# A change to a kernel

A Trainium2 kernel in Tile for eight cores. Each change is traced through the code before it is run; then its result is given, and at the end why.

## The inputs

From the reference program:

~~~python
kernel_name = 'mk_adaln_d2_jaxref_r8_fe2360'
~~~

The reference program's inputs, by name, type and shape, before any split over the cores:

~~~text
L0_attn_x: bfloat16 [8, 512, 128]
L0_attn_w_qkv: bfloat16 [384, 128]
L0_attn_w_proj: bfloat16 [128, 128]
L0_attn_b_proj: bfloat16 [128]
L0_ffn_gamma: bfloat16 [128]
L0_ffn_beta: bfloat16 [128]
L0_ffn_Wg: bfloat16 [8, 128]
L0_ffn_W1: bfloat16 [8, 128, 512]
L0_ffn_b1: bfloat16 [8, 512]
L0_ffn_W2: bfloat16 [8, 512, 128]
L0_ffn_b2: bfloat16 [8, 128]
L0_c: bfloat16 [8, 128]
L0_wmod: bfloat16 [128, 768]
L1_attn_Wq: bfloat16 [128, 128]
L1_attn_bq: bfloat16 [128]
L1_attn_Wk: bfloat16 [128, 128]
L1_attn_bk: bfloat16 [128]
L1_attn_Wv: bfloat16 [128, 1024]
L1_attn_bv: bfloat16 [1024]
L1_attn_gamma: bfloat16 [128]
L1_attn_beta: bfloat16 [128]
L1_ffn_gate_w: bfloat16 [8, 128]
L1_ffn_expert_w: bfloat16 [8, 128, 128]
L1_c: bfloat16 [8, 128]
L1_wmod: bfloat16 [128, 768]
~~~

## The kernel

This version passes the check below.

~~~python
import concourse.tile as tile
from concourse import mybir
import concourse.bass as bass
F32 = mybir.dt.float32
BF = mybir.dt.bfloat16
U32 = mybir.dt.uint32
A = mybir.AluOpType
AF = mybir.ActivationFunctionType
X = mybir.AxisListType.X
R8 = ("core_a", "core_b", "hbm")
def input_shard_spec():
    return {
        "L0_attn_x": (R8, None, None),
        "L0_c": (R8, None),
        "L1_c": (R8, None),
    }
def kernel(tc, ins, outs):
    nc = tc.nc
    V, S, G, T, Y = nc.vector, nc.scalar, nc.gpsimd, nc.tensor, nc.sync
    import contextlib
    with contextlib.ExitStack() as st:
        sp = st.enter_context(tc.sbuf_pool(name="sb", bufs=1))
        def sb(shape, dt, name):
            return sp.tile(shape, dt, name=name)
        xt = sb([128, 4, 128], BF, "xt")
        Y.dma_start(out=xt[:], in_=ins["L0_attn_x"][0].rearrange("(c p) d -> p c d", p=128))
        cc_ = sb([128, 2], BF, "cc_")
        Y.dma_start(out=cc_[:, 0:1], in_=ins["L0_c"].rearrange("a d -> d a"))
        Y.dma_start(out=cc_[:, 1:2], in_=ins["L1_c"].rearrange("a d -> d a"))
        wmod = sb([128, 2, 768], BF, "wmod")
        S.dma_start(out=wmod[:, 0, :], in_=ins["L0_wmod"][:, :])
        wqkv = sb([128, 3, 128], BF, "wqkv")
        Y.dma_start(out=wqkv[:], in_=ins["L0_attn_w_qkv"].rearrange("(j p) d -> p j d", p=128))
        wpr = sb([128, 128], BF, "wpr")
        Y.dma_start(out=wpr[:], in_=ins["L0_attn_w_proj"][:, :])
        S.dma_start(out=wmod[:, 1, :], in_=ins["L1_wmod"][:, :])
        W1 = sb([128, 8, 512], BF, "W1")
        W2 = sb([128, 8, 4, 128], BF, "W2")
        rows = sb([8, 2, 128], BF, "rows")
        Y.dma_start(out=rows[:, 0, :], in_=ins["L0_ffn_Wg"][:, :])
        Y.dma_start(out=rows[:, 1, :], in_=ins["L1_ffn_gate_w"][:, :])
        b1r = sb([32, 128], BF, "b1r")
        Y.dma_start(out=b1r[:], in_=ins["L0_ffn_b1"].rearrange("e (k f) -> (e k) f", f=128))
        b2r = sb([8, 128], BF, "b2r")
        Y.dma_start(out=b2r[:], in_=ins["L0_ffn_b2"][:, :])
        vecs = sb([8, 128], BF, "vecs")
        for i, n in enumerate(["L0_ffn_gamma", "L0_ffn_beta", "L1_attn_gamma", "L1_attn_beta", "L0_attn_b_proj", "L1_attn_bq", "L1_attn_bk"]):
            G.dma_start(out=vecs[i:i + 1, :], in_=ins[n].rearrange("(a d) -> a d", a=1))
        bpr = sb([1, 128], BF, "bpr")
        G.dma_start(out=bpr[:], in_=ins["L0_attn_b_proj"].rearrange("(a d) -> a d", a=1))
        bvr = sb([1, 1024], BF, "bvr")
        G.dma_start(out=bvr[:], in_=ins["L1_attn_bv"].rearrange("(a d) -> a d", a=1))
        for i in range(4):
            S.dma_start(out=W1[:, 2 * i:2 * i + 2, :], in_=ins["L0_ffn_W1"][2 * i:2 * i + 2].rearrange("e d f -> d e f"))
            Y.dma_start(out=W2[:, 2 * i:2 * i + 2], in_=ins["L0_ffn_W2"][2 * i:2 * i + 2].rearrange("e (k p) d -> p e k d", p=128))
        wq = sb([128, 2, 128], BF, "wq")
        Y.dma_start(out=wq[:, 0, :], in_=ins["L1_attn_Wq"][:, :])
        Y.dma_start(out=wq[:, 1, :], in_=ins["L1_attn_Wk"][:, :])
        wv = sb([128, 1024], BF, "wv")
        S.dma_start(out=wv[:], in_=ins["L1_attn_Wv"][:, :])
        ew = sb([128, 8, 128], BF, "ew")
        S.dma_start(out=ew[:], in_=ins["L1_ffn_expert_w"].rearrange("e f h -> f e h"))
        ident = sb([128, 128], BF, "ident")
        V.memset(ident[:], 0.0)
        G.affine_select(out=ident[:], in_=ident[:], pattern=[[-1, 128]], compare_op=A.not_equal, fill=1.0, base=0, channel_multiplier=1)
        mask = sb([128, 128], BF, "mask")
        V.memset(mask[:], 1.0)
        G.affine_select(out=mask[:].rearrange("p (b e) -> p b e", e=8), in_=mask[:].rearrange("p (b e) -> p b e", e=8), pattern=[[-8, 16], [0, 8]], compare_op=A.is_ge, fill=0.0, base=0, channel_multiplier=1)
        G.affine_select(out=mask[:].rearrange("p (b e) -> p b e", e=8), in_=mask[:].rearrange("p (b e) -> p b e", e=8), pattern=[[8, 16], [0, 8]], compare_op=A.is_ge, fill=0.0, base=7, channel_multiplier=-1)
        eps = sb([128, 2], F32, "eps")
        V.memset(eps[:, 0:1], 1e-5)
        V.memset(eps[:, 1:2], 1e-6)
        ones = sb([1, 128], BF, "ones")
        V.memset(ones[:], 1.0)
        iota8 = sb([128, 8], F32, "iota8")
        G.iota(iota8[:], pattern=[[1, 8]], base=0, channel_multiplier=0, allow_small_or_imprecise_dtypes=True)
        with contextlib.ExitStack() as ph:
            pp = ph.enter_context(tc.psum_pool(name="ps", bufs=1))
            def psb(name="b1", shape=(128, 512), dt=F32, bufs=4):
                return pp.tile(list(shape), dt, name=name, tag=name, bufs=bufs)
            def pst(shape, dt):
                return pp.tile(list(shape), dt, name="pt", tag="pt", bufs=2)
            sc = sb([128, 2], F32, "sc")
            S.activation(out=sc[:], in_=cc_[:], func=AF.Exp, scale=-1.0)
            V.tensor_scalar_add(sc[:], sc[:], 1.0)
            V.reciprocal(out=sc[:], in_=sc[:])
            sil = sb([128, 2], F32, "sil")
            V.tensor_tensor(out=sil[:], in0=sc[:], in1=cc_[:], op=A.mult)
            silh = sb([128, 2, 2], BF, "silh")
            V.tensor_copy(out=silh[:, :, 0], in_=sil[:])
            V.tensor_tensor(out=silh[:, :, 1], in0=sil[:], in1=silh[:, :, 0], op=A.subtract)
            mp = pst([128, 12, 2], F32)
            for l in range(2):
                for j in range(6):
                    T.matmul(mp[:, l * 6 + j, :], lhsT=wmod[:, l, j * 128:(j + 1) * 128], rhs=silh[:, l, :], start=True, stop=True)
            mod = sb([128, 2, 6], F32, "mod")
            V.tensor_reduce(out=mod[:].rearrange("p l j -> p (l j)"), in_=mp[:], axis=X, op=A.add)
            modp = sb([128, 2, 2], F32, "modp")
            V.tensor_scalar_add(modp[:], mod[:, :, 1::3], 1.0)
            sg = sb([128, 2, 2], F32, "sg")
            V.tensor_scalar(out=sg[:], in0=mod[:, :, 2::3], scalar1=0.0, scalar2=2.0, op0=A.is_ge, op1=A.mult)
            mg = sb([128, 2, 2], F32, "mg")
            V.scalar_tensor_tensor(out=mg[:], in0=mod[:, :, 2::3], scalar=-1.0, in1=mod[:, :, 2::3], op0=A.mult, op1=A.max)
            V.tensor_scalar_max(mg[:], mg[:], 0.25)
            gg = sb([128, 2, 2], BF, "gg")
            V.scalar_tensor_tensor(out=gg[:], in0=sg[:], scalar=-1.0, in1=mg[:], op0=A.add, op1=A.mult)
            modb = sb([128, 2, 6], BF, "modb")
            V.tensor_copy(out=modb[:], in_=mod[:])
            rb = sb([128, 2, 4, 128], F32, "rb")
            for l in range(2):
                pr = psb()
                srcs = [modb[:, l, 4 - 3 * l:5 - 3 * l], modb[:, l, 3 - 3 * l:4 - 3 * l], gg[:, l, 0:1], gg[:, l, 1:2]]
                for i, s in enumerate(srcs):
                    T.matmul(pr[:, i * 128:(i + 1) * 128], lhsT=s.to_broadcast([128, 128]), rhs=ident[:], start=True, stop=True)
                V.tensor_scalar_add(rb[:, l, 0, :], pr[:, 0:128], 1.0)
                S.copy(out=rb[:, l, 1:4, :], in_=pr[:, 128:512].rearrange("p (a b) -> p a b", a=3))
            wT = sb([128, 4, 128], BF, "wT")
            pw = pst([128, 4, 128], BF)
            for j in range(3):
                T.transpose(out=pw[:, j, :], in_=wqkv[:, j, :], identity=ident[:])
            T.transpose(out=pw[:, 3, :], in_=wpr[:], identity=ident[:])
            V.tensor_copy(out=wT[:, 0:3, :], in_=pw[:, 0:3, :])
            V.tensor_tensor(out=wT[:, 3, :], in0=pw[:, 3, :], in1=rb[:, 0, 2, :], op=A.mult)
            bpg = sb([1, 128], BF, "bpg")
            V.tensor_tensor(out=bpg[:], in0=bpr[:], in1=rb[0:1, 0, 2, :], op=A.mult)
            psm = pst([128, 64], BF)
            T.transpose(out=psm[:, 0:8], in_=rows[:, 0, :], identity=ident[0:8, 0:8])
            T.transpose(out=psm[:, 8:16], in_=rows[:, 1, :], identity=ident[0:8, 0:8])
            T.transpose(out=psm[:, 16:48], in_=b1r[:], identity=ident[0:32, 0:32])
            T.transpose(out=psm[:, 48:55], in_=vecs[0:7, :], identity=ident[0:7, 0:7])
            gwT = sb([128, 2, 8], BF, "gwT")
            V.tensor_copy(out=gwT[:], in_=psm[:, 0:16].rearrange("p (a b) -> p a b", a=2))
            cols = sb([128, 40], F32, "cols")
            V.tensor_copy(out=cols[:, 0:36], in_=psm[:, 16:52])
            def rstd_of(mv, name):
                r = sb([128, 4], F32, name)
                S.activation(out=r[:], in_=mv[:, :, 1], func=AF.Ln, bias=eps[:, 0:1])
                S.activation(out=r[:], in_=r[:], func=AF.Exp, scale=-0.5)
                return r
            def stats(src, name):
                s6 = sb([128, 4, 6], F32, name + "s")
                mv = sb([128, 4, 2], F32, name + "m")
                for c in range(4):
                    V.bn_stats(out=s6[:, c, :], in_=src[:, c, :])
                for c in range(4):
                    V.bn_aggr(out=mv[:, c, :], in_=s6[:, c, :])
                return mv, rstd_of(mv, name + "r")
            def norm(dst, src, mv, r):
                for c in range(4):
                    V.tensor_scalar(out=dst[:, c, :], in0=src[:, c, :], scalar1=mv[:, c, 0:1], scalar2=r[:, c:c + 1], op0=A.subtract, op1=A.mult)
            def toT(dst, src, scale, bias):
                p = pst([128, 512], BF)
                for c in range(4):
                    T.transpose(out=p[:, c * 128:(c + 1) * 128], in_=src[:, c, :], identity=ident[:])
                V.tensor_scalar(out=dst[:], in0=p[:], scalar1=scale, scalar2=bias, op0=A.mult, op1=A.add)
            mv, r = stats(xt, "l0")
            xh = sb([128, 4, 128], BF, "xh")
            norm(xh, xt, mv, r)
            hT = sb([128, 512], BF, "hT")
            toT(hT, xh, modp[:, 0, 0:1], mod[:, 0, 0:1])
            pq = psb()
            T.matmul(pq[:], lhsT=wT[:, 0, :], rhs=hT[:], start=True, stop=True)
            pk = psb()
            pv = psb()
            for c in range(4):
                T.matmul(pk[:, c * 128:(c + 1) * 128], lhsT=hT[:, c * 128:(c + 1) * 128], rhs=wT[:, 1, :], start=True, stop=True)
                T.matmul(pv[:, c * 128:(c + 1) * 128], lhsT=hT[:, c * 128:(c + 1) * 128], rhs=wT[:, 2, :], start=True, stop=True)
            def elu1(ps, name):
                e = sb([128, 512], BF, name + "e")
                S.activation(out=e[:], in_=ps[:], func=AF.Exp)
                V.tensor_scalar_min(e[:], e[:], 1.0)
                o = sb([128, 512], BF, name)
                V.scalar_tensor_tensor(out=o[:], in0=ps[:], scalar=1.0, in1=e[:], op0=A.add, op1=A.max)
                return o
            kf = elu1(pk, "kf")
            va = sb([128, 4, 129], BF, "va")
            V.memset(va[:, :, 128:129], 1.0)
            S.copy(out=va[:, :, 0:128], in_=pv[:].rearrange("p (c d) -> p c d", c=4))
            pkv = pst([128, 129], F32)
            for c in range(4):
                T.matmul(pkv[:], lhsT=kf[:, c * 128:(c + 1) * 128], rhs=va[:, c, :], start=(c == 0), stop=(c == 3))
            qf = elu1(pq, "qf")
            kvs = sb([128, 2, 128], BF, "kvs")
            V.tensor_tensor(out=kvs[:, 0, :], in0=pkv[:, 0:128], in1=mask[:], op=A.mult)
            ks = sb([128, 1], F32, "ks")
            V.tensor_copy(out=ks[:], in_=pkv[:, 128:129])
            V.tensor_scalar(out=kvs[:, 1, :], in0=mask[:], scalar1=ks[:], scalar2=None, op0=A.mult)
            pnum = psb()
            pden = psb()
            T.matmul(pden[:], lhsT=kvs[:, 1, :], rhs=qf[:], start=True, stop=True)
            T.matmul(pnum[:], lhsT=kvs[:, 0, :], rhs=qf[:], start=True, stop=True)
            z = sb([128, 512], F32, "z")
            S.activation(out=z[:], in_=pden[:], func=AF.Ln, bias=eps[:, 1:2])
            S.activation(out=z[:], in_=z[:], func=AF.Exp, scale=-1.0)
            oT = sb([128, 512], BF, "oT")
            V.tensor_tensor(out=oT[:], in0=pnum[:], in1=z[:], op=A.mult)
            px = psb()
            for c in range(4):
                T.matmul(px[:, c * 128:(c + 1) * 128], lhsT=oT[:, c * 128:(c + 1) * 128], rhs=wT[:, 3, :], start=True, stop=False)
                T.matmul(px[:, c * 128:(c + 1) * 128], lhsT=ones[:], rhs=bpg[:], start=False, stop=True)
            x1 = sb([128, 4, 128], F32, "x1")
            V.tensor_tensor(out=x1[:], in0=px[:].rearrange("p (c d) -> p c d", c=4), in1=xt[:], op=A.add)
            def adaln(x_, l, nm):
                mv, r = stats(x_, nm + "a")
                xh_ = sb([128, 4, 128], F32, nm + "xh")
                norm(xh_, x_, mv, r)
                h = sb([128, 4, 128], F32, nm + "h")
                V.tensor_tensor(out=h[:], in0=xh_[:], in1=rb[:, l, 0:1, :].to_broadcast([128, 4, 128]), op=A.mult)
                V.tensor_tensor(out=h[:], in0=h[:], in1=rb[:, l, 1:2, :].to_broadcast([128, 4, 128]), op=A.add)
                mv, r = stats(h, nm + "b")
                n = sb([128, 4, 128], BF, nm + "n")
                norm(n, h, mv, r)
                return h, n
            h, n = adaln(x1, 0, "f0")
            xnT = sb([128, 512], BF, "xnT")
            toT(xnT, n, cols[:, 32:33], cols[:, 33:34])
            acc = sb([128, 4, 128], F32, "acc")
            G.tensor_tensor(out=acc[:], in0=h[:], in1=rb[:, 0, 3:4, :].to_broadcast([128, 4, 128]), op=A.mult)
            G.tensor_tensor(out=acc[:], in0=acc[:], in1=x1[:], op=A.add)
            for e in range(8):
                G.tensor_tensor(out=W2[:, e], in0=W2[:, e], in1=rb[:, 0, 3:4, :].to_broadcast([128, 4, 128]), op=A.mult)
            V.tensor_tensor(out=b2r[:], in0=b2r[:], in1=rb[0:8, 0, 3, :], op=A.mult)
            pl = pst([128, 4, 8], F32)
            for c in range(4):
                T.matmul(pl[:, c, :], lhsT=xnT[:, c * 128:(c + 1) * 128], rhs=gwT[:, 0, :], start=True, stop=True)
            lg = sb([128, 4, 8], F32, "lg")
            V.tensor_copy(out=lg[:], in_=pl[:])
            m8 = sb([128, 4, 8], F32, "m8")
            sel = sb([128, 4, 8], F32, "sel")
            top2 = sb([128, 4, 8], F32, "top2")
            for c in range(4):
                V.max(out=m8[:, c, :], in_=lg[:, c, :])
            V.tensor_copy(out=top2[:], in_=m8[:, :, 0:1].to_broadcast([128, 4, 8]))
            V.tensor_copy(out=top2[:, :, 1:2], in_=m8[:, :, 1:2])
            V.tensor_tensor(out=lg[:], in0=lg[:], in1=m8[:, :, 0:1].to_broadcast([128, 4, 8]), op=A.subtract)
            V.tensor_tensor(out=m8[:], in0=m8[:], in1=top2[:, :, 0:1].to_broadcast([128, 4, 8]), op=A.subtract)
            ex = sb([128, 4, 8], F32, "ex")
            S.activation(out=ex[:], in_=lg[:], func=AF.Exp)
            V.tensor_tensor(out=sel[:], in0=lg[:], in1=m8[:, :, 1:2].to_broadcast([128, 4, 8]), op=A.is_ge)
            zz = sb([128, 4], F32, "zz")
            V.tensor_reduce(out=zz[:], in_=ex[:], axis=X, op=A.add)
            gts = sb([128, 4, 8], F32, "gts")
            V.tensor_tensor(out=gts[:], in0=ex[:], in1=sel[:], op=A.mult)
            dn = sb([128, 4], F32, "dn")
            V.tensor_reduce(out=dn[:], in_=gts[:], axis=X, op=A.add)
            V.scalar_tensor_tensor(out=dn[:], in0=zz[:], scalar=1e-9, in1=dn[:], op0=A.mult, op1=A.add)
            V.reciprocal(out=dn[:], in_=dn[:])
            V.tensor_tensor(out=gts[:], in0=gts[:], in1=dn[:].unsqueeze(2).to_broadcast([128, 4, 8]), op=A.mult)
            gtb = sb([128, 4, 8], BF, "gtb")
            V.tensor_copy(out=gtb[:], in_=gts[:])
            pg = pst([8, 512], BF)
            for c in range(4):
                T.transpose(out=pg[:, c * 128:(c + 1) * 128], in_=gtb[:, c, :], identity=ident[:])
            gT = sb([8, 512], BF, "gT")
            V.tensor_copy(out=gT[:], in_=pg[:])
            pb = psb("y", bufs=2)
            for c in range(4):
                T.matmul(pb[:, c * 128:(c + 1) * 128], lhsT=gT[:, c * 128:(c + 1) * 128], rhs=b2r[:], start=True, stop=True)
            V.tensor_tensor(out=acc[:], in0=pb[:].rearrange("p (c d) -> p c d", c=4), in1=acc[:], op=A.add)
            hid = {}
            hp = ph.enter_context(tc.sbuf_pool(name="hid", bufs=3))
            def up(e):
                t = hp.tile([128, 4, 512], BF, name="hidt")
                for k in range(4):
                    p = psb()
                    T.matmul(p[:], lhsT=W1[:, e, k * 128:(k + 1) * 128], rhs=xnT[:], start=True, stop=True)
                    S.activation(out=t[:, k, :], in_=p[:], func=AF.Gelu_apprx_tanh, bias=cols[:, e * 4 + k:e * 4 + k + 1])
                hid[e] = t
            def down(e):
                t = hid[e]
                p = psb("y", bufs=2)
                for c in range(4):
                    for k in range(4):
                        T.matmul(p[:, c * 128:(c + 1) * 128], lhsT=t[:, k, c * 128:(c + 1) * 128], rhs=W2[:, e, k, :], start=(k == 0), stop=(k == 3))
                for c in range(4):
                    V.scalar_tensor_tensor(out=acc[:, c, :], in0=p[:, c * 128:(c + 1) * 128], scalar=gts[:, c, e:e + 1], in1=acc[:, c, :], op0=A.mult, op1=A.add)
            up(0)
            for e in range(1, 8):
                up(e)
                down(e - 1)
            down(7)
            x2 = acc
            wqp = sb([128, 2, 8, 32], BF, "wqp")
            V.memset(wqp[:], 0.0)
            for w in range(2):
                G.tensor_copy(out=wqp[:, w, :, 0:16], in_=wq[:, w, :].rearrange("p (h k) -> p h k", h=8))
            brow = sb([1, 2, 8, 32], BF, "brow")
            V.memset(brow[:], 0.0)
            V.memset(brow[:, 1, :, 16:17], 1.0)
            bqk = sb([1, 2, 128], BF, "bqk")
            G.dma_start(out=bqk[:, 0, :], in_=ins["L1_attn_bq"].rearrange("(a d) -> a d", a=1))
            G.dma_start(out=bqk[:, 1, :], in_=ins["L1_attn_bk"].rearrange("(a d) -> a d", a=1))
            for w in range(2):
                V.tensor_copy(out=brow[:, w, :, 0:16], in_=bqk[:, w, :].rearrange("p (h k) -> p h k", h=8))
            pbc = pst([128, 4], F32)
            for w in range(2):
                for g in range(2):
                    T.matmul(pbc[:, w * 2 + g:w * 2 + g + 1], lhsT=brow[:, w, 4 * g:4 * g + 4, :].rearrange("p a b -> p (a b)"), rhs=ones[0:1, 0:1], start=True, stop=True)
            bcol = sb([128, 4], F32, "bcol")
            V.tensor_copy(out=bcol[:], in_=pbc[:])
            V.tensor_scalar(out=bcol[:, 0:2], in0=bcol[:, 0:2], scalar1=0.25, scalar2=None, op0=A.mult)
            wvs = sb([128, 128], BF, "wvs")
            bvs = sb([1, 128], BF, "bvs")
            with nc.allow_low_precision(reason="weights are bf16"):
                V.tensor_reduce(out=wvs[:], in_=wv[:].rearrange("p (a b) -> p a b", b=8), axis=X, op=A.add)
                V.tensor_reduce(out=bvs[:], in_=bvr[:].rearrange("p (a b) -> p a b", b=8), axis=X, op=A.add)
            ewT = sb([128, 8, 128], BF, "ewT")
            for hh in range(2):
                p = pst([128, 4, 128], BF)
                for e in range(4):
                    T.transpose(out=p[:, e, :], in_=ew[:, hh * 4 + e, :], identity=ident[:])
                V.tensor_tensor(out=ewT[:, hh * 4:hh * 4 + 4, :], in0=p[:], in1=ident[:].unsqueeze(1).to_broadcast([128, 4, 128]), op=A.add)
                G.tensor_tensor(out=ewT[:, hh * 4:hh * 4 + 4, :], in0=ewT[:, hh * 4:hh * 4 + 4, :], in1=rb[:, 1, 3:4, :].to_broadcast([128, 4, 128]), op=A.mult)
            _, n1 = adaln(x2, 1, "l1")
            nT = sb([128, 512], BF, "nT")
            toT(nT, n1, cols[:, 34:35], cols[:, 35:36])
            qk = sb([128, 4, 512], BF, "qk")
            for w in range(2):
                for g in range(2):
                    p = psb()
                    T.matmul(p[:], lhsT=wqp[:, w, 4 * g:4 * g + 4, :].rearrange("p a b -> p (a b)"), rhs=nT[:], start=True, stop=True)
                    V.tensor_scalar(out=qk[:, w * 2 + g, :], in0=p[:], scalar1=0.25 if w == 0 else 1.0, scalar2=bcol[:, w * 2 + g:w * 2 + g + 1], op0=A.mult, op1=A.add)
            vp = sb([128, 4, 8, 32], BF, "vp")
            V.memset(vp[:, :, :, 16:32], 0.0)
            V.memset(vp[:, :, :, 16:17], 1.0)
            pvv = psb()
            for c in range(4):
                T.matmul(pvv[:, c * 128:(c + 1) * 128], lhsT=nT[:, c * 128:(c + 1) * 128], rhs=wvs[:], start=True, stop=False)
                T.matmul(pvv[:, c * 128:(c + 1) * 128], lhsT=ones[:], rhs=bvs[:], start=False, stop=True)
            S.copy(out=vp[:, :, :, 0:16], in_=pvv[:].rearrange("p (c h k) -> p c h k", c=4, h=8))
        res = sb([128, 4, 128], BF, "res")
        with tc.psum_pool(name="ps2", bufs=1) as pp, tc.sbuf_pool(name="pr", bufs=3) as prp:
            for c in range(4):
                g, j0 = c // 2, (c % 2) * 2
                pav = pp.tile([128, 512], F32, name="pav", tag="pav", bufs=1)
                for t in range(4):
                    ps = pp.tile([128, 2, 512], F32, name="sc", tag="sc", bufs=2)
                    for i in range(2):
                        j = j0 + i
                        T.matmul(ps[:, i, :], lhsT=qk[32 * j:32 * j + 32, 2 + g, t * 128:(t + 1) * 128], rhs=qk[32 * j:32 * j + 32, g, :], start=True, stop=True, tile_position=(32 * j, 0))
                    p = prp.tile([128, 2, 512], BF, name="prob")
                    S.activation(out=p[:], in_=ps[:], func=AF.Exp)
                    for i in range(2):
                        T.matmul(pav[32 * i:32 * i + 32, :], lhsT=vp[:, t, 2 * c + i, :], rhs=p[:, i, :], start=(t == 0), stop=(t == 3), tile_position=(0, 32 * i))
                at = prp.tile([64, 512], BF, name="at")
                V.tensor_copy(out=at[:], in_=pav[0:64, :])
                po = pp.tile([128, 8, 32], F32, name="po", tag="po", bufs=1)
                for sr in range(8):
                    for i in range(2):
                        T.matmul(po[64 * i:64 * i + 64, sr, :], lhsT=at[32 * i:32 * i + 32, sr::8], rhs=ident[32 * i:32 * i + 32, 32 * i:32 * i + 32], start=True, stop=True, tile_position=(32 * i, 64 * i))
                rc = prp.tile([128, 8], F32, name="rc")
                V.reciprocal(out=rc[:], in_=po[:, :, 16])
                x3 = prp.tile([128, 128], F32, name="x3")
                V.tensor_tensor(out=x3[:].rearrange("p (a b) -> p a b", a=8), in0=po[:, :, 0:16], in1=rc[:].unsqueeze(2).to_broadcast([128, 8, 16]), op=A.mult)
                V.tensor_tensor(out=x3[:], in0=x3[:], in1=rb[:, 1, 2, :], op=A.mult)
                V.tensor_tensor(out=x3[:], in0=x3[:], in1=x2[:, c, :], op=A.add)
                s6 = prp.tile([128, 6], F32, name="s6")
                V.bn_stats(out=s6[:], in_=x3[:])
                mv = prp.tile([128, 2], F32, name="mv")
                V.bn_aggr(out=mv[:], in_=s6[:])
                rr = prp.tile([128, 1], F32, name="rr")
                S.activation(out=rr[:], in_=mv[:, 1:2], func=AF.Ln, bias=eps[:, 0:1])
                S.activation(out=rr[:], in_=rr[:], func=AF.Exp, scale=-0.5)
                x3n = prp.tile([128, 128], BF, name="x3n")
                V.tensor_scalar(out=x3n[:], in0=x3[:], scalar1=mv[:, 0:1], scalar2=rr[:], op0=A.subtract, op1=A.mult)
                pT = pp.tile([128, 128], BF, name="pT", tag="po", bufs=1)
                T.transpose(out=pT[:], in_=x3n[:], identity=ident[:])
                h2 = prp.tile([128, 128], BF, name="h2")
                V.tensor_scalar(out=h2[:], in0=pT[:], scalar1=modp[:, 1, 1:2], scalar2=mod[:, 1, 3:4], op0=A.mult, op1=A.add)
                pgt = pp.tile([128, 8], F32, name="pgt", tag="po", bufs=1)
                T.matmul(pgt[:], lhsT=h2[:], rhs=gwT[:, 1, :], start=True, stop=True)
                py = pp.tile([128, 2, 512], F32, name="py", tag="py", bufs=1)
                for i in range(2):
                    T.matmul(py[:, i, :], lhsT=h2[:], rhs=ewT[:, 4 * i:4 * i + 4, :].rearrange("p a b -> p (a b)"), start=True, stop=True)
                gs = prp.tile([128, 8], F32, name="gs")
                V.tensor_copy(out=gs[:], in_=pgt[:])
                gm = prp.tile([128, 8], F32, name="gm")
                V.max(out=gm[:], in_=gs[:])
                gi = prp.tile([128, 8], U32, name="gi")
                V.max_index(out=gi[:], in_max=gm[:], in_values=gs[:])
                gf = prp.tile([128, 1], F32, name="gf")
                V.tensor_copy(out=gf[:], in_=gi[:, 0:1])
                oh = prp.tile([128, 8], F32, name="oh")
                V.tensor_scalar(out=oh[:], in0=iota8[:], scalar1=gf[:], scalar2=None, op0=A.is_equal)
                for e in range(8):
                    o = x3[:] if e < 7 else res[:, c, :]
                    V.scalar_tensor_tensor(out=o, in0=py[:, e // 4, (e % 4) * 128:(e % 4) * 128 + 128], scalar=oh[:, e:e + 1], in1=x3[:], op0=A.mult, op1=A.add)
        every = sb([128, 8, 512], BF, "every")
        with tc.collective(replica_groups=[list(range(8))], shared_outs=[every[:]], sems=1) as cc:
            (recv,) = cc.sems
            cc.remote_dma_broadcast_einops(every[:], res[:].rearrange("p c d -> p (c d)"), remote_sem=recv, repeat="R p f -> S p R f")
            cc.wait_inc(recv, 16, acquire=[every[:]])
        for r in range(8):
            (Y if r % 2 else S).dma_start(out=outs[0][r].rearrange("(c p) d -> p c d", p=128), in_=every[:, r, :].rearrange("p (c d) -> p c d", c=4))
~~~

## The check

Each version is built for the chip and then run in the instruction-level simulator with its race detector on. The run must end, and the outputs must be finite and agree with the reference within bounds. A version can fail by a data race, a semaphore race, a deadlock, NaN or inf, wrong values, a read of memory that it has not written, or a refusal by the build. The simulator fills memory that was never written with NaN and refuses most reads of bytes that still belong to an earlier tile. Tile gives a tile its slot at its first write; tiles of one tag take their slots in the order in which the code first writes them, while other ready work may be reordered; a deadlock over slots is found when the kernel is built. The race detector takes semaphore waits and drains, with what follows from them, as order. Queue order serves between TensorE's matmuls and transposes, except in the row-tile case below; on another engine it does not order a compute instruction's write after an earlier compute instruction's read, whatever the distance. It also counts as data races, when nothing orders them, two engines on one PSUM bank and 32-partition quadrant, reads included; two matmuls from different row tiles of one tiling mode into one bank and quadrant; and two Pool instructions in which different Q7 cores both read or both write the same 16 partitions, the cores being counted from each operand's start partition. A wait on an engine's compute instruction covers its earlier compute instructions. Most reads of SBUF or PSUM bytes last written under another tensor's name are refused, padding included.

## Change 1, to the kernel above

~~~diff
--- before.py
+++ after.py
@@ -22,44 +22,42 @@
         sp = st.enter_context(tc.sbuf_pool(name="sb", bufs=1))
         def sb(shape, dt, name):
             return sp.tile(shape, dt, name=name)
+        S.preload_act_table_set("natural_log_exp_and_others")
         xt = sb([128, 4, 128], BF, "xt")
-        Y.dma_start(out=xt[:], in_=ins["L0_attn_x"][0].rearrange("(c p) d -> p c d", p=128))
         cc_ = sb([128, 2], BF, "cc_")
-        Y.dma_start(out=cc_[:, 0:1], in_=ins["L0_c"].rearrange("a d -> d a"))
-        Y.dma_start(out=cc_[:, 1:2], in_=ins["L1_c"].rearrange("a d -> d a"))
         wmod = sb([128, 2, 768], BF, "wmod")
-        S.dma_start(out=wmod[:, 0, :], in_=ins["L0_wmod"][:, :])
         wqkv = sb([128, 3, 128], BF, "wqkv")
-        Y.dma_start(out=wqkv[:], in_=ins["L0_attn_w_qkv"].rearrange("(j p) d -> p j d", p=128))
         wpr = sb([128, 128], BF, "wpr")
-        Y.dma_start(out=wpr[:], in_=ins["L0_attn_w_proj"][:, :])
-        S.dma_start(out=wmod[:, 1, :], in_=ins["L1_wmod"][:, :])
         W1 = sb([128, 8, 512], BF, "W1")
         W2 = sb([128, 8, 4, 128], BF, "W2")
         rows = sb([8, 2, 128], BF, "rows")
+        b1r = sb([32, 128], BF, "b1r")
+        b2r = sb([8, 128], BF, "b2r")
+        colb = sb([128, 4], BF, "colb")
+        bpr = sb([1, 128], BF, "bpr")
+        bvr = sb([1, 1024], BF, "bvr")
+        bqr = sb([1, 128], BF, "bqr")
+        wq = sb([128, 2, 128], BF, "wq")
+        wv = sb([128, 1024], BF, "wv")
+        ew = sb([128, 8, 128], BF, "ew")
+        Y.dma_start(out=xt[:], in_=ins["L0_attn_x"][0].rearrange("(c p) d -> p c d", p=128))
+        S.dma_start(out=cc_[:, 0:1], in_=ins["L0_c"].rearrange("a d -> d a"))
+        Y.dma_start(out=wqkv[:], in_=ins["L0_attn_w_qkv"].rearrange("(j p) d -> p j d", p=128))
+        S.dma_start(out=wmod[:, 0, :], in_=ins["L0_wmod"][:, :])
+        S.dma_start(out=cc_[:, 1:2], in_=ins["L1_c"].rearrange("a d -> d a"))
+        Y.dma_start(out=wpr[:], in_=ins["L0_attn_w_proj"][:, :])
         Y.dma_start(out=rows[:, 0, :], in_=ins["L0_ffn_Wg"][:, :])
-        Y.dma_start(out=rows[:, 1, :], in_=ins["L1_ffn_gate_w"][:, :])
-        b1r = sb([32, 128], BF, "b1r")
+        S.dma_start(out=W1[:], in_=ins["L0_ffn_W1"].rearrange("e d f -> d e f"))
         Y.dma_start(out=b1r[:], in_=ins["L0_ffn_b1"].rearrange("e (k f) -> (e k) f", f=128))
-        b2r = sb([8, 128], BF, "b2r")
         Y.dma_start(out=b2r[:], in_=ins["L0_ffn_b2"][:, :])
-        vecs = sb([8, 128], BF, "vecs")
-        for i, n in enumerate(["L0_ffn_gamma", "L0_ffn_beta", "L1_attn_gamma", "L1_attn_beta", "L0_attn_b_proj", "L1_attn_bq", "L1_attn_bk"]):
-            G.dma_start(out=vecs[i:i + 1, :], in_=ins[n].rearrange("(a d) -> a d", a=1))
-        bpr = sb([1, 128], BF, "bpr")
-        G.dma_start(out=bpr[:], in_=ins["L0_attn_b_proj"].rearrange("(a d) -> a d", a=1))
-        bvr = sb([1, 1024], BF, "bvr")
-        G.dma_start(out=bvr[:], in_=ins["L1_attn_bv"].rearrange("(a d) -> a d", a=1))
-        for i in range(4):
-            S.dma_start(out=W1[:, 2 * i:2 * i + 2, :], in_=ins["L0_ffn_W1"][2 * i:2 * i + 2].rearrange("e d f -> d e f"))
-            Y.dma_start(out=W2[:, 2 * i:2 * i + 2], in_=ins["L0_ffn_W2"][2 * i:2 * i + 2].rearrange("e (k p) d -> p e k d", p=128))
-        wq = sb([128, 2, 128], BF, "wq")
+        Y.dma_start(out=W2[:, 0:4], in_=ins["L0_ffn_W2"][0:4].rearrange("e (k p) d -> p e k d", p=128))
+        Y.dma_start(out=W2[:, 4:8], in_=ins["L0_ffn_W2"][4:8].rearrange("e (k p) d -> p e k d", p=128))
+        Y.dma_start(out=wmod[:, 1, :], in_=ins["L1_wmod"][:, :])
         Y.dma_start(out=wq[:, 0, :], in_=ins["L1_attn_Wq"][:, :])
         Y.dma_start(out=wq[:, 1, :], in_=ins["L1_attn_Wk"][:, :])
-        wv = sb([128, 1024], BF, "wv")
-        S.dma_start(out=wv[:], in_=ins["L1_attn_Wv"][:, :])
-        ew = sb([128, 8, 128], BF, "ew")
-        S.dma_start(out=ew[:], in_=ins["L1_ffn_expert_w"].rearrange("e f h -> f e h"))
+        Y.dma_start(out=wv[:], in_=ins["L1_attn_Wv"][:, :])
+        Y.dma_start(out=ew[:], in_=ins["L1_ffn_expert_w"].rearrange("e f h -> f e h"))
+        Y.dma_start(out=rows[:, 1, :], in_=ins["L1_ffn_gate_w"][:, :])
         ident = sb([128, 128], BF, "ident")
         V.memset(ident[:], 0.0)
         G.affine_select(out=ident[:], in_=ident[:], pattern=[[-1, 128]], compare_op=A.not_equal, fill=1.0, base=0, channel_multiplier=1)
@@ -72,6 +70,11 @@
         V.memset(eps[:, 1:2], 1e-6)
         ones = sb([1, 128], BF, "ones")
         V.memset(ones[:], 1.0)
+        for i, n in enumerate(["L0_ffn_gamma", "L0_ffn_beta", "L1_attn_gamma", "L1_attn_beta"]):
+            G.dma_start(out=colb[:, i:i + 1], in_=ins[n].rearrange("(d a) -> d a", a=1))
+        G.dma_start(out=bpr[:], in_=ins["L0_attn_b_proj"].rearrange("(a d) -> a d", a=1))
+        G.dma_start(out=bvr[:], in_=ins["L1_attn_bv"].rearrange("(a d) -> a d", a=1))
+        G.dma_start(out=bqr[:], in_=ins["L1_attn_bq"].rearrange("(a d) -> a d", a=1))
         iota8 = sb([128, 8], F32, "iota8")
         G.iota(iota8[:], pattern=[[1, 8]], base=0, channel_multiplier=0, allow_small_or_imprecise_dtypes=True)
         with contextlib.ExitStack() as ph:
@@ -81,7 +84,8 @@
             def pst(shape, dt):
                 return pp.tile(list(shape), dt, name="pt", tag="pt", bufs=2)
             sc = sb([128, 2], F32, "sc")
-            S.activation(out=sc[:], in_=cc_[:], func=AF.Exp, scale=-1.0)
+            V.tensor_scalar_max(sc[:], cc_[:], -80.0)
+            S.activation(out=sc[:], in_=sc[:], func=AF.Exp, scale=-1.0)
             V.tensor_scalar_add(sc[:], sc[:], 1.0)
             V.reciprocal(out=sc[:], in_=sc[:])
             sil = sb([128, 2], F32, "sil")
@@ -107,6 +111,7 @@
             modb = sb([128, 2, 6], BF, "modb")
             V.tensor_copy(out=modb[:], in_=mod[:])
             rb = sb([128, 2, 4, 128], F32, "rb")
+            rbb = sb([128, 2, 2, 128], BF, "rbb")
             for l in range(2):
                 pr = psb()
                 srcs = [modb[:, l, 4 - 3 * l:5 - 3 * l], modb[:, l, 3 - 3 * l:4 - 3 * l], gg[:, l, 0:1], gg[:, l, 1:2]]
@@ -114,6 +119,7 @@
                     T.matmul(pr[:, i * 128:(i + 1) * 128], lhsT=s.to_broadcast([128, 128]), rhs=ident[:], start=True, stop=True)
                 V.tensor_scalar_add(rb[:, l, 0, :], pr[:, 0:128], 1.0)
                 S.copy(out=rb[:, l, 1:4, :], in_=pr[:, 128:512].rearrange("p (a b) -> p a b", a=3))
+                V.tensor_copy(out=rbb[:, l], in_=rb[:, l, 0:2, :])
             wT = sb([128, 4, 128], BF, "wT")
             pw = pst([128, 4, 128], BF)
             for j in range(3):
@@ -127,11 +133,11 @@
             T.transpose(out=psm[:, 0:8], in_=rows[:, 0, :], identity=ident[0:8, 0:8])
             T.transpose(out=psm[:, 8:16], in_=rows[:, 1, :], identity=ident[0:8, 0:8])
             T.transpose(out=psm[:, 16:48], in_=b1r[:], identity=ident[0:32, 0:32])
-            T.transpose(out=psm[:, 48:55], in_=vecs[0:7, :], identity=ident[0:7, 0:7])
             gwT = sb([128, 2, 8], BF, "gwT")
             V.tensor_copy(out=gwT[:], in_=psm[:, 0:16].rearrange("p (a b) -> p a b", a=2))
             cols = sb([128, 40], F32, "cols")
-            V.tensor_copy(out=cols[:, 0:36], in_=psm[:, 16:52])
+            V.tensor_copy(out=cols[:, 0:32], in_=psm[:, 16:48])
+            V.tensor_copy(out=cols[:, 32:36], in_=colb[:])
             def rstd_of(mv, name):
                 r = sb([128, 4], F32, name)
                 S.activation(out=r[:], in_=mv[:, :, 1], func=AF.Ln, bias=eps[:, 0:1])
@@ -167,10 +173,12 @@
                 T.matmul(pv[:, c * 128:(c + 1) * 128], lhsT=hT[:, c * 128:(c + 1) * 128], rhs=wT[:, 2, :], start=True, stop=True)
             def elu1(ps, name):
                 e = sb([128, 512], BF, name + "e")
-                S.activation(out=e[:], in_=ps[:], func=AF.Exp)
-                V.tensor_scalar_min(e[:], e[:], 1.0)
+                S.activation(out=e[:], in_=ps[:], func=AF.Relu, scale=-1.0)
+                S.activation(out=e[:], in_=e[:], func=AF.Exp, scale=-1.0)
+                r = sb([128, 512], BF, name + "r")
+                V.tensor_scalar_max(r[:], ps[:], 0.0)
                 o = sb([128, 512], BF, name)
-                V.scalar_tensor_tensor(out=o[:], in0=ps[:], scalar=1.0, in1=e[:], op0=A.add, op1=A.max)
+                V.tensor_tensor(out=o[:], in0=r[:], in1=e[:], op=A.add)
                 return o
             kf = elu1(pk, "kf")
             va = sb([128, 4, 129], BF, "va")
@@ -202,11 +210,11 @@
             V.tensor_tensor(out=x1[:], in0=px[:].rearrange("p (c d) -> p c d", c=4), in1=xt[:], op=A.add)
             def adaln(x_, l, nm):
                 mv, r = stats(x_, nm + "a")
-                xh_ = sb([128, 4, 128], F32, nm + "xh")
+                xh_ = sb([128, 4, 128], BF, nm + "xh")
                 norm(xh_, x_, mv, r)
-                h = sb([128, 4, 128], F32, nm + "h")
-                V.tensor_tensor(out=h[:], in0=xh_[:], in1=rb[:, l, 0:1, :].to_broadcast([128, 4, 128]), op=A.mult)
-                V.tensor_tensor(out=h[:], in0=h[:], in1=rb[:, l, 1:2, :].to_broadcast([128, 4, 128]), op=A.add)
+                h = sb([128, 4, 128], BF, nm + "h")
+                V.tensor_tensor(out=h[:], in0=xh_[:], in1=rbb[:, l, 0:1, :].to_broadcast([128, 4, 128]), op=A.mult)
+                V.tensor_tensor(out=h[:], in0=h[:], in1=rbb[:, l, 1:2, :].to_broadcast([128, 4, 128]), op=A.add)
                 mv, r = stats(h, nm + "b")
                 n = sb([128, 4, 128], BF, nm + "n")
                 norm(n, h, mv, r)
@@ -226,26 +234,37 @@
             lg = sb([128, 4, 8], F32, "lg")
             V.tensor_copy(out=lg[:], in_=pl[:])
             m8 = sb([128, 4, 8], F32, "m8")
-            sel = sb([128, 4, 8], F32, "sel")
-            top2 = sb([128, 4, 8], F32, "top2")
+            i8 = sb([128, 4, 8], U32, "i8")
             for c in range(4):
                 V.max(out=m8[:, c, :], in_=lg[:, c, :])
-            V.tensor_copy(out=top2[:], in_=m8[:, :, 0:1].to_broadcast([128, 4, 8]))
-            V.tensor_copy(out=top2[:, :, 1:2], in_=m8[:, :, 1:2])
-            V.tensor_tensor(out=lg[:], in0=lg[:], in1=m8[:, :, 0:1].to_broadcast([128, 4, 8]), op=A.subtract)
-            V.tensor_tensor(out=m8[:], in0=m8[:], in1=top2[:, :, 0:1].to_broadcast([128, 4, 8]), op=A.subtract)
+            for c in range(4):
+                V.max_index(out=i8[:, c, :], in_max=m8[:, c, :], in_values=lg[:, c, :])
+            V.tensor_tensor(out=m8[:], in0=m8[:], in1=m8[:, :, 0:1].to_broadcast([128, 4, 8]), op=A.subtract)
+            th = sb([128, 4, 8], F32, "th")
+            S.activation(out=th[:], in_=m8[:], func=AF.Tanh, scale=0.5)
+            idf = sb([128, 4, 2], F32, "idf")
+            V.tensor_copy(out=idf[:], in_=i8[:, :, 0:2])
+            oh1 = sb([128, 4, 8], F32, "oh1")
+            oh2 = sb([128, 4, 8], F32, "oh2")
+            iob = iota8[:].unsqueeze(1).to_broadcast([128, 4, 8])
+            V.tensor_tensor(out=oh1[:], in0=iob, in1=idf[:, :, 0:1].to_broadcast([128, 4, 8]), op=A.is_equal)
+            V.tensor_tensor(out=oh2[:], in0=iob, in1=idf[:, :, 1:2].to_broadcast([128, 4, 8]), op=A.is_equal)
+            td = sb([128, 4, 8], F32, "td")
+            V.tensor_scalar(out=td[:], in0=th[:], scalar1=-1.0, scalar2=1.0, op0=A.mult, op1=A.add)
+            V.reciprocal(out=td[:], in_=td[:])
             ex = sb([128, 4, 8], F32, "ex")
-            S.activation(out=ex[:], in_=lg[:], func=AF.Exp)
-            V.tensor_tensor(out=sel[:], in0=lg[:], in1=m8[:, :, 1:2].to_broadcast([128, 4, 8]), op=A.is_ge)
+            V.scalar_tensor_tensor(out=ex[:], in0=th[:], scalar=1.0, in1=td[:], op0=A.add, op1=A.mult)
             zz = sb([128, 4], F32, "zz")
             V.tensor_reduce(out=zz[:], in_=ex[:], axis=X, op=A.add)
-            gts = sb([128, 4, 8], F32, "gts")
-            V.tensor_tensor(out=gts[:], in0=ex[:], in1=sel[:], op=A.mult)
             dn = sb([128, 4], F32, "dn")
-            V.tensor_reduce(out=dn[:], in_=gts[:], axis=X, op=A.add)
+            V.tensor_tensor(out=dn[:], in0=ex[:, :, 0], in1=ex[:, :, 1], op=A.add)
             V.scalar_tensor_tensor(out=dn[:], in0=zz[:], scalar=1e-9, in1=dn[:], op0=A.mult, op1=A.add)
             V.reciprocal(out=dn[:], in_=dn[:])
-            V.tensor_tensor(out=gts[:], in0=gts[:], in1=dn[:].unsqueeze(2).to_broadcast([128, 4, 8]), op=A.mult)
+            V.tensor_tensor(out=ex[:, :, 0:2], in0=ex[:, :, 0:2], in1=dn[:].unsqueeze(2).to_broadcast([128, 4, 2]), op=A.mult)
+            gts = sb([128, 4, 8], F32, "gts")
+            V.tensor_tensor(out=oh1[:], in0=oh1[:], in1=ex[:, :, 0:1].to_broadcast([128, 4, 8]), op=A.mult)
+            V.tensor_tensor(out=oh2[:], in0=oh2[:], in1=ex[:, :, 1:2].to_broadcast([128, 4, 8]), op=A.mult)
+            V.tensor_tensor(out=gts[:], in0=oh1[:], in1=oh2[:], op=A.add)
             gtb = sb([128, 4, 8], BF, "gtb")
             V.tensor_copy(out=gtb[:], in_=gts[:])
             pg = pst([8, 512], BF)
@@ -283,22 +302,19 @@
             wqp = sb([128, 2, 8, 32], BF, "wqp")
             V.memset(wqp[:], 0.0)
             for w in range(2):
-                G.tensor_copy(out=wqp[:, w, :, 0:16], in_=wq[:, w, :].rearrange("p (h k) -> p h k", h=8))
-            brow = sb([1, 2, 8, 32], BF, "brow")
+                V.tensor_scalar(out=wqp[:, w, :, 0:16], in0=wq[:, w, :].rearrange("p (h k) -> p h k", h=8), scalar1=0.5, scalar2=None, op0=A.mult)
+            brow = sb([1, 8, 32], BF, "brow")
             V.memset(brow[:], 0.0)
-            V.memset(brow[:, 1, :, 16:17], 1.0)
-            bqk = sb([1, 2, 128], BF, "bqk")
-            G.dma_start(out=bqk[:, 0, :], in_=ins["L1_attn_bq"].rearrange("(a d) -> a d", a=1))
-            G.dma_start(out=bqk[:, 1, :], in_=ins["L1_attn_bk"].rearrange("(a d) -> a d", a=1))
-            for w in range(2):
-                V.tensor_copy(out=brow[:, w, :, 0:16], in_=bqk[:, w, :].rearrange("p (h k) -> p h k", h=8))
-            pbc = pst([128, 4], F32)
-            for w in range(2):
-                for g in range(2):
-                    T.matmul(pbc[:, w * 2 + g:w * 2 + g + 1], lhsT=brow[:, w, 4 * g:4 * g + 4, :].rearrange("p a b -> p (a b)"), rhs=ones[0:1, 0:1], start=True, stop=True)
-            bcol = sb([128, 4], F32, "bcol")
+            V.tensor_scalar(out=brow[:, :, 0:16], in0=bqr[:].rearrange("p (h k) -> p h k", h=8), scalar1=0.5, scalar2=None, op0=A.mult)
+            pbc = pst([128, 2], F32)
+            for g in range(2):
+                T.matmul(pbc[:, g:g + 1], lhsT=brow[:, 4 * g:4 * g + 4, :].rearrange("p a b -> p (a b)"), rhs=ones[0:1, 0:1], start=True, stop=True)
+            bcol = sb([128, 2], F32, "bcol")
             V.tensor_copy(out=bcol[:], in_=pbc[:])
-            V.tensor_scalar(out=bcol[:, 0:2], in0=bcol[:, 0:2], scalar1=0.25, scalar2=None, op0=A.mult)
+            hsel = sb([128, 2, 8], BF, "hsel")
+            V.memset(hsel[:], 1.0)
+            G.affine_select(out=hsel[:], in_=hsel[:], pattern=[[128, 2], [-32, 8]], compare_op=A.is_ge, fill=0.0, base=0, channel_multiplier=1)
+            G.affine_select(out=hsel[:], in_=hsel[:], pattern=[[-128, 2], [32, 8]], compare_op=A.is_ge, fill=0.0, base=31, channel_multiplier=-1)
             wvs = sb([128, 128], BF, "wvs")
             bvs = sb([1, 128], BF, "bvs")
             with nc.allow_low_precision(reason="weights are bf16"):
@@ -314,44 +330,59 @@
             _, n1 = adaln(x2, 1, "l1")
             nT = sb([128, 512], BF, "nT")
             toT(nT, n1, cols[:, 34:35], cols[:, 35:36])
-            qk = sb([128, 4, 512], BF, "qk")
-            for w in range(2):
-                for g in range(2):
-                    p = psb()
-                    T.matmul(p[:], lhsT=wqp[:, w, 4 * g:4 * g + 4, :].rearrange("p a b -> p (a b)"), rhs=nT[:], start=True, stop=True)
-                    V.tensor_scalar(out=qk[:, w * 2 + g, :], in0=p[:], scalar1=0.25 if w == 0 else 1.0, scalar2=bcol[:, w * 2 + g:w * 2 + g + 1], op0=A.mult, op1=A.add)
-            vp = sb([128, 4, 8, 32], BF, "vp")
-            V.memset(vp[:, :, :, 16:32], 0.0)
+            qz = sb([128, 8, 512], BF, "qz")
+            G.memset(qz[:], 0.0)
+            kk = sb([128, 2, 512], BF, "kk")
+            sq = sb([128, 4, 512], BF, "sq")
+            for g in range(2):
+                pq = psb()
+                T.matmul(pq[:], lhsT=wqp[:, 0, 4 * g:4 * g + 4, :].rearrange("p a b -> p (a b)"), rhs=nT[:], start=True, stop=True)
+                pk = psb()
+                T.matmul(pk[:], lhsT=wqp[:, 1, 4 * g:4 * g + 4, :].rearrange("p a b -> p (a b)"), rhs=nT[:], start=True, stop=True)
+                S.activation(out=sq[:, g, :], in_=pq[:], func=AF.Square, bias=bcol[:, g:g + 1])
+                V.tensor_copy(out=kk[:, g, :], in_=pk[:])
+                S.activation(out=sq[:, 2 + g, :], in_=pk[:], func=AF.Square)
+                for j in range(4):
+                    r = slice(32 * j, 32 * j + 32)
+                    V.tensor_scalar(out=qz[r, 4 * g + j, :].rearrange("p (b a) -> p b a", b=8), in0=pq[r, :].rearrange("p (a b) -> p b a", b=8), scalar1=bcol[r, g:g + 1], scalar2=None, op0=A.add)
+            vp = sb([128, 4, 8, 17], BF, "vp")
             V.memset(vp[:, :, :, 16:17], 1.0)
             pvv = psb()
             for c in range(4):
                 T.matmul(pvv[:, c * 128:(c + 1) * 128], lhsT=nT[:, c * 128:(c + 1) * 128], rhs=wvs[:], start=True, stop=False)
                 T.matmul(pvv[:, c * 128:(c + 1) * 128], lhsT=ones[:], rhs=bvs[:], start=False, stop=True)
             S.copy(out=vp[:, :, :, 0:16], in_=pvv[:].rearrange("p (c h k) -> p c h k", c=4, h=8))
-        res = sb([128, 4, 128], BF, "res")
-        with tc.psum_pool(name="ps2", bufs=1) as pp, tc.sbuf_pool(name="pr", bufs=3) as prp:
-            for c in range(4):
-                g, j0 = c // 2, (c % 2) * 2
-                pav = pp.tile([128, 512], F32, name="pav", tag="pav", bufs=1)
+            nrm = sb([8, 2], F32, "nrm")
+            for w in range(2):
+                p = psb()
+                for g in range(2):
+                    T.matmul(p[0:8, :], lhsT=hsel[:, g, :], rhs=sq[:, 2 * w + g, :], start=(g == 0), stop=(g == 1))
+                V.tensor_reduce(out=nrm[:, w:w + 1], in_=p[0:8, :], axis=X, op=A.max)
+            nrb = sb([8, 1], BF, "nrb")
+            V.tensor_scalar(out=nrb[:], in0=nrm[:, 0:1], scalar1=nrm[:, 1:2], scalar2=0.51, op0=A.add, op1=A.mult)
+            pbm = pst([128, 8], F32)
+            T.matmul(pbm[:], lhsT=nrb[:].to_broadcast([8, 128]), rhs=ident[0:8, 0:8], start=True, stop=True)
+            negM = sb([128, 1], F32, "negM")
+            V.tensor_reduce(out=negM[:], in_=pbm[:], axis=X, op=A.max, negate=True)
+        res = [sb([128, 128], BF, "res%d" % c) for c in range(4)]
+        with tc.psum_pool(name="ps2", bufs=1, reuse_waits="tile") as pp, tc.sbuf_pool(name="pr", bufs=3) as prp:
+            for c in range(4):
+                g = c // 2
+                po = pp.tile([128, 8, 2, 17], F32, name="po", tag="po", bufs=2)
                 for t in range(4):
                     ps = pp.tile([128, 2, 512], F32, name="sc", tag="sc", bufs=2)
                     for i in range(2):
-                        j = j0 + i
-                        T.matmul(ps[:, i, :], lhsT=qk[32 * j:32 * j + 32, 2 + g, t * 128:(t + 1) * 128], rhs=qk[32 * j:32 * j + 32, g, :], start=True, stop=True, tile_position=(32 * j, 0))
+                        T.matmul(ps[:, i, :], lhsT=kk[:, g, t * 128:(t + 1) * 128], rhs=qz[:, 2 * c + i, :], start=True, stop=True)
                     p = prp.tile([128, 2, 512], BF, name="prob")
-                    S.activation(out=p[:], in_=ps[:], func=AF.Exp)
-                    for i in range(2):
-                        T.matmul(pav[32 * i:32 * i + 32, :], lhsT=vp[:, t, 2 * c + i, :], rhs=p[:, i, :], start=(t == 0), stop=(t == 3), tile_position=(0, 32 * i))
-                at = prp.tile([64, 512], BF, name="at")
-                V.tensor_copy(out=at[:], in_=pav[0:64, :])
-                po = pp.tile([128, 8, 32], F32, name="po", tag="po", bufs=1)
-                for sr in range(8):
-                    for i in range(2):
-                        T.matmul(po[64 * i:64 * i + 64, sr, :], lhsT=at[32 * i:32 * i + 32, sr::8], rhs=ident[32 * i:32 * i + 32, 32 * i:32 * i + 32], start=True, stop=True, tile_position=(32 * i, 64 * i))
+                    S.activation(out=p[:], in_=ps[:], func=AF.Exp, bias=negM[:])
+                    for sr in range(8):
+                        T.matmul(po[:, sr].rearrange("p a b -> p (a b)"), lhsT=p[:, :, sr * 64:(sr + 1) * 64], rhs=vp[:, t, 2 * c:2 * c + 2, :].rearrange("p a b -> p (a b)"), start=(t == 0 and sr == 0), stop=(t == 3 and sr == 7), skip_group_check=True)
                 rc = prp.tile([128, 8], F32, name="rc")
-                V.reciprocal(out=rc[:], in_=po[:, :, 16])
                 x3 = prp.tile([128, 128], F32, name="x3")
-                V.tensor_tensor(out=x3[:].rearrange("p (a b) -> p a b", a=8), in0=po[:, :, 0:16], in1=rc[:].unsqueeze(2).to_broadcast([128, 8, 16]), op=A.mult)
+                for i in range(2):
+                    r = slice(64 * i, 64 * i + 64)
+                    V.reciprocal(out=rc[r], in_=po[r, :, i, 16])
+                    V.tensor_tensor(out=x3[r].rearrange("p (a b) -> p a b", a=8), in0=po[r, :, i, 0:16], in1=rc[r].unsqueeze(2).to_broadcast([64, 8, 16]), op=A.mult)
                 V.tensor_tensor(out=x3[:], in0=x3[:], in1=rb[:, 1, 2, :], op=A.mult)
                 V.tensor_tensor(out=x3[:], in0=x3[:], in1=x2[:, c, :], op=A.add)
                 s6 = prp.tile([128, 6], F32, name="s6")
@@ -363,15 +394,17 @@
                 S.activation(out=rr[:], in_=rr[:], func=AF.Exp, scale=-0.5)
                 x3n = prp.tile([128, 128], BF, name="x3n")
                 V.tensor_scalar(out=x3n[:], in0=x3[:], scalar1=mv[:, 0:1], scalar2=rr[:], op0=A.subtract, op1=A.mult)
-                pT = pp.tile([128, 128], BF, name="pT", tag="po", bufs=1)
+                pT = pp.tile([128, 128], BF, name="pT", tag="tl", bufs=2)
                 T.transpose(out=pT[:], in_=x3n[:], identity=ident[:])
                 h2 = prp.tile([128, 128], BF, name="h2")
                 V.tensor_scalar(out=h2[:], in0=pT[:], scalar1=modp[:, 1, 1:2], scalar2=mod[:, 1, 3:4], op0=A.mult, op1=A.add)
-                pgt = pp.tile([128, 8], F32, name="pgt", tag="po", bufs=1)
+                pgt = pp.tile([128, 8], F32, name="pgt", tag="tl", bufs=2)
                 T.matmul(pgt[:], lhsT=h2[:], rhs=gwT[:, 1, :], start=True, stop=True)
-                py = pp.tile([128, 2, 512], F32, name="py", tag="py", bufs=1)
+                py = []
                 for i in range(2):
-                    T.matmul(py[:, i, :], lhsT=h2[:], rhs=ewT[:, 4 * i:4 * i + 4, :].rearrange("p a b -> p (a b)"), start=True, stop=True)
+                    pyi = pp.tile([128, 512], F32, name="py", tag="tl", bufs=2)
+                    T.matmul(pyi[:], lhsT=h2[:], rhs=ewT[:, 4 * i:4 * i + 4, :].rearrange("p a b -> p (a b)"), start=True, stop=True)
+                    py.append(pyi)
                 gs = prp.tile([128, 8], F32, name="gs")
                 V.tensor_copy(out=gs[:], in_=pgt[:])
                 gm = prp.tile([128, 8], F32, name="gm")
@@ -383,12 +416,11 @@
                 oh = prp.tile([128, 8], F32, name="oh")
                 V.tensor_scalar(out=oh[:], in0=iota8[:], scalar1=gf[:], scalar2=None, op0=A.is_equal)
                 for e in range(8):
-                    o = x3[:] if e < 7 else res[:, c, :]
-                    V.scalar_tensor_tensor(out=o, in0=py[:, e // 4, (e % 4) * 128:(e % 4) * 128 + 128], scalar=oh[:, e:e + 1], in1=x3[:], op0=A.mult, op1=A.add)
-        every = sb([128, 8, 512], BF, "every")
-        with tc.collective(replica_groups=[list(range(8))], shared_outs=[every[:]], sems=1) as cc:
-            (recv,) = cc.sems
-            cc.remote_dma_broadcast_einops(every[:], res[:].rearrange("p c d -> p (c d)"), remote_sem=recv, repeat="R p f -> S p R f")
-            cc.wait_inc(recv, 16, acquire=[every[:]])
-        for r in range(8):
-            (Y if r % 2 else S).dma_start(out=outs[0][r].rearrange("(c p) d -> p c d", p=128), in_=every[:, r, :].rearrange("p (c d) -> p c d", c=4))
+                    o = x3[:] if e < 7 else res[c][:]
+                    V.scalar_tensor_tensor(out=o, in0=py[e // 4][:, (e % 4) * 128:(e % 4) * 128 + 128], scalar=oh[:, e:e + 1], in1=x3[:], op0=A.mult, op1=A.add)
+        every = [sb([128, 8, 128], BF, "every%d" % c) for c in range(4)]
+        with tc.collective(replica_groups=[list(range(8))], shared_outs=[e[:] for e in every], sems=4) as cc:
+            for c in range(4):
+                cc.remote_dma_broadcast_einops(every[c][:], res[c][:], remote_sem=cc.sems[c], repeat="R p f -> S p R f")
+                cc.wait_inc(cc.sems[c], 16, acquire=[every[c][:]])
+                Y.dma_start(out=outs[0][:, c * 128:(c + 1) * 128, :].rearrange("r p d -> p r d"), in_=every[c][:])
~~~

### Trace

1. Hunks in order.
 - Loads: `preload_act_table_set`; DMAs spread anew over SP and ACT; `vecs` becomes `colb`, `bqr` is added, W1 is one DMA, W2 two.
 - `sc` gets a clamp at -80.
 - `rbb`, a BF copy of `rb[:, l, 0:2]`; `cols` is filled in two copies.
 - `elu1` is rewritten; `adaln` keeps `xh_` and `h` in BF.
 - Routing uses `max_index`, `Tanh` and one-hots.
 - `wqp` is scaled by 0.5; `brow`/`bcol` serve q only; `hsel` is new.
 - `qz`, `kk`, `sq`, `vp` 17 wide, `nrm`, `negM`.
 - Attention: tags po (2), sc (2), tl (2); `pav` and `at` are gone.
 - Four `res`, four `every`, four semaphores.

2. Are new names written before they are read? `colb[:, i:i + 1]` for i = 0..3 covers all 4 columns. `cols[:, 0:32]` comes from `psm[:, 16:48]` and `cols[:, 32:36]` from `colb`, so `cols[:, 32:33]` is still L0 gamma and 35 the L1 beta. The dropped psm columns 48..54 have no reader left. `wmod[:, 1, :]` and `cc_[:, 1:2]` still load; only the queue differs, and Tile supplies the waits. W2 halves 0:4 and 4:8 cover 8 experts. All these loads are BF to BF with no cast, so HWDGE is legal.

3. `elu1`: e = exp(-relu(-x)) = exp(min(x, 0)), r = max(x, 0), o = r + e. For x = 2 this gives 3, for x = -1 it gives exp(-1), as before. Do the ACT read of `ps` and the Vector read `V.tensor_scalar_max(r[:], ps[:], 0.0)` collide in one bank? They have no data dependence on each other. Tile serialises two engines in one bank of one tensor, reads included, so the pair is ordered. The same holds for `S.activation(out=sq...)` beside `V.tensor_copy(out=kk...)` and the four `pq[r, :]` reads.

4. Routing. `V.max` gives all 8 logits sorted; `max_index` reads `m8` before the subtraction, and Tile keeps that write after it. With d = m - max, (1 + tanh(d/2)) / (1 - tanh(d/2)) = exp(d). At d = 0 it is 1; at d = -40 th is -1, td 0.5 and ex 0, all finite. zz sums eight exponentials, dn is ex0 + ex1 + 1e-9 zz, as before. oh1 and oh2 place the two weights.

5. Does `V.tensor_tensor(out=m8[:], in0=m8[:], in1=m8[:, :, 0:1].to_broadcast([128, 4, 8]), op=A.subtract)` read an input that it overwrites? Yes: element 0 of each c becomes 0 while elements 1..7 still need it. The old code took the maximum from `top2`. A strictly serial evaluation would leave m8[1..7] unsubtracted and spoil ex. The Trainium skill's VectorE page draws an eight-slice pipeline in which a result is written about eight cycles after its read. In row c = 0 the last needed read of column 0 is cycle 7 and its write comes at about cycle 8; rows 1..3 repeat that with the same distance. An evaluation that takes inputs first also gives the right value. This stays a residual risk, not a shown failure.

6. `adaln` in BF: `rbb[:, l]` is copied after both writes of `rb[:, l, 0:2]`. `h` feeds the Pool product into F32 `acc`. The extra rounding is about 2^-9 relative, and `n` was BF already. A near-tied routing choice could flip, which nothing printed bounds.

7. q and k. Both halves of `wqp` are scaled 0.5, so the product has 0.25, and `bqr` is scaled 0.5 too. The key bias disappears: q·bk is one constant per query over all keys, which softmax cancels. `brow` is [1, 8, 32]; slice 4g:4g+4 gives 128 columns, output one column.

8. `qz`: position b*64 + a receives query 8a + b. For g = 1, j = 2 the row block is 64..95 and the plane is head 6. Other rows remain at the memset zero, ordered before by Tile. Contracting 128 partitions of `kk[:, g]` with `qz[:, 2 * c + i]` keeps only that head; c = 3, i = 1 is head 7, g = 1. Pads 16..31 are zero in `wqp` and `brow`.

9. `hsel`: kept where 0 <= p + 128g - 32h <= 31, so h = 4g + p//32. The norms accumulate over g, start at g = 0, and read only p[0:8]. `nrb` is 0.51 (max q² + max k²) per head, above q·k. `pbm` holds nrb[j] on each partition through the identity; `negM` takes the negated maximum. A shift common to all keys cancels in the division; underflow would need M of many tens, and nothing printed suggests norms that large. All operands are on legal engines: Pool touches no PSUM.

10. Attention PSUM. po is 8*2*17*4 = 1088 bytes, one bank, two slots; sc is 2 banks by 2; tl is 2. The sum is 8 of 8. For po, only t = 0, sr = 0 starts: it clears the whole bank's bits over M = 128, all four quadrants. sr = 1..7 at t = 0 find clear bits and overwrite disjoint columns; t = 1..3 add. Those are one bank and TensorE order. This is the first idiom on the Trainium skill's PSUM page. lhsT `p[:, :, sr * 64:(sr + 1) * 64]` has 2*64 = 128 columns in a two-level pattern, rhs has 34, out 34. A two-level free pattern is expressible in the engine's operands.

11. Output map: row 64i + a, plane sr, own head i: `po[r, :, i, 0:16]` divided by column 16, the sum from `vp[..., 16:17]` = 1. The old code placed query 8a + sr of head 2c + i on the same row and columns. `vp` has all 17 columns written.

12. Slots of tl: pT takes slot 0, pgt slot 1, py0 waits for `h2` (pT's reader), py1 waits for the `gs` copy. That copy is written after the py1 matmul in the code. Is this a cycle? `gs` needs only the pgt matmul, so it is ready and may be placed ahead; py1 then gets slot 1. In c = 1, pT needs py0's last read, e = 3, and pgt at most py1's, e = 7; neither depends on c = 1. For c = 3 it is the same, and nothing follows. No cycle is found.

13. First-pool slots: the g loop takes four b1 tiles, pvv takes the first freed, then two norm tiles. Each has readers that need no later tile. pbc, the ewT tiles and pbm rotate over two pt slots, likewise.

14. Tail. Each `every[c]` is [128, 8, 128] and each `res[c]` [128, 128], matching the einops. Semaphore c gets one broadcast's increments and one wait for 16, the number used before for one broadcast; no semaphore is shared. All cores issue c = 0..3 in the same order, so no core waits on a later step of a peer. The output DMA follows `acquire=[every[c][:]]` and writes rows c*128.. of all r, which covers the output once. The meaning of `reuse_waits="tile"` and `skip_group_check` is not printed.

15. Weighing: no certain fault is found. The riskiest new access is the self-overlapping `m8` subtraction, followed by the bf16 `h` before discrete routing; the shared po bank opens with `start=(t == 0 and sr == 0)`. Unprinted builder options leave some doubt. The forecast is that this version passes; if it fails, wrong values are the likeliest form.

Verdict before the run: it passes the check (chance of passing: 68 in 100).

### Result

The version was refused by the build.

~~~text
AssertionError: matmul: the stationary operand (lhsT) lowers to [[1024, 128], [512, 2], [1, 64]], which must be a [K, M] pattern with exactly one free dimension (got 3 dims including the partition dim); slice or rearrange lhsT so its free dims merge (the compiler back end: "RHS AP can only have one free dimension")
~~~

## Why change 1 failed

Another version passed the same check. Against the failing version:

~~~diff
--- before.py
+++ after.py
@@ -239,9 +239,10 @@
                 V.max(out=m8[:, c, :], in_=lg[:, c, :])
             for c in range(4):
                 V.max_index(out=i8[:, c, :], in_max=m8[:, c, :], in_values=lg[:, c, :])
-            V.tensor_tensor(out=m8[:], in0=m8[:], in1=m8[:, :, 0:1].to_broadcast([128, 4, 8]), op=A.subtract)
+            m8d = sb([128, 4, 8], F32, "m8d")
+            V.tensor_tensor(out=m8d[:], in0=m8[:], in1=m8[:, :, 0:1].to_broadcast([128, 4, 8]), op=A.subtract)
             th = sb([128, 4, 8], F32, "th")
-            S.activation(out=th[:], in_=m8[:], func=AF.Tanh, scale=0.5)
+            S.activation(out=th[:], in_=m8d[:], func=AF.Tanh, scale=0.5)
             idf = sb([128, 4, 2], F32, "idf")
             V.tensor_copy(out=idf[:], in_=i8[:, :, 0:2])
             oh1 = sb([128, 4, 8], F32, "oh1")
@@ -373,10 +374,10 @@
                     ps = pp.tile([128, 2, 512], F32, name="sc", tag="sc", bufs=2)
                     for i in range(2):
                         T.matmul(ps[:, i, :], lhsT=kk[:, g, t * 128:(t + 1) * 128], rhs=qz[:, 2 * c + i, :], start=True, stop=True)
-                    p = prp.tile([128, 2, 512], BF, name="prob")
-                    S.activation(out=p[:], in_=ps[:], func=AF.Exp, bias=negM[:])
+                    p = prp.tile([128, 8, 2, 64], BF, name="prob")
+                    S.activation(out=p[:].rearrange("p b i a -> p i b a"), in_=ps[:].rearrange("p i (b a) -> p i b a", b=8), func=AF.Exp, bias=negM[:])
                     for sr in range(8):
-                        T.matmul(po[:, sr].rearrange("p a b -> p (a b)"), lhsT=p[:, :, sr * 64:(sr + 1) * 64], rhs=vp[:, t, 2 * c:2 * c + 2, :].rearrange("p a b -> p (a b)"), start=(t == 0 and sr == 0), stop=(t == 3 and sr == 7), skip_group_check=True)
+                        T.matmul(po[:, sr].rearrange("p a b -> p (a b)"), lhsT=p[:, sr].rearrange("p i a -> p (i a)"), rhs=vp[:, t, 2 * c:2 * c + 2, :].rearrange("p a b -> p (a b)"), start=(t == 0 and sr == 0), stop=(t == 3 and sr == 7), skip_group_check=True)
                 rc = prp.tile([128, 8], F32, name="rc")
                 x3 = prp.tile([128, 128], F32, name="x3")
                 for i in range(2):
~~~

The refused operand is `lhsT=p[:, :, sr * 64:(sr + 1) * 64]`, cut from `p = prp.tile([128, 2, 512], BF, name="prob")`. One partition row holds 2*512 = 1024 elements. The slice keeps both heads, 512 elements apart, and 64 adjacent elements of each, which gives the message's `[[1024, 128], [512, 2], [1, 64]]`. The two free dims would merge only if the outer step were 64, and it is 512. The rule comes from the message: the stationary operand must be "a [K, M] pattern with exactly one free dimension". The moving operand and the output are not what it names; both of those are rearranged from adjacent elements and do merge.

The repair declares `p` as `[128, 8, 2, 64]`, so `p[:, sr]` is 2*64 = 128 adjacent elements and `p[:, sr].rearrange("p i a -> p (i a)")` has one free dim. The permutation moves to the output of the Exp activation, where several free dims are accepted, as that passing build shows. The column order i*64 + a is unchanged, so this cures the fault and does not merely silence the check.

The other hunk, which introduces `m8d`, plays no part in this refusal.

On a chip. The build refuses this version, so no program exists and nothing reaches a chip.

The trace in hindsight. Step 10 went wrong. It formed the deciding shape, "128 columns in a two-level pattern", and closed it with "A two-level free pattern is expressible in the engine's operands". That general statement about operands was taken to cover the stationary one without a line that says the build accepts such a pattern there. The code gave a hint: nearby multi-dim stationary slices are flattened first, as in `brow[:, 4 * g:4 * g + 4, :].rearrange("p a b -> p (a b)")`, whereas `p[:, :, sr * 64:(sr + 1) * 64]` cannot be flattened, its outer step being 512 and its inner run 64. The one-free-dim rule itself is printed in the message.

Step 5 left the in-place `m8` subtraction as a residual risk. The passing version writes `m8d` instead, so it does not have that overlap; whether the overlap gave wrong values is not run. Step 5's use of the eight-slice depth as a safe read-to-write distance was an inference. Step 10's bank count, 2 + 4 + 2 = 8, holds. Step 15 carried the error of step 10 into its weighing: it named the `m8` subtraction as the riskiest access and wrong values as the likeliest failure, while the build refused the operand that step 10 had passed.

To carry over. When a change makes a slice of a multi-dim tile the stationary operand of a matmul, write out its [step, count] pairs and check that the free dims merge into one: the outer step must equal the inner step times the inner count.
